# A change to a kernel

A Trainium2 kernel in raw Bass. Each change is traced through the code before it is run; then its result is given, and at the end why.

## The inputs

The reference program's inputs, by name, type and shape:

~~~text
x: float32 [1, 256, 256]
ctx_1024: float32 [1, 4096, 256]
mask_Bx1xS2_bk0: bool [1, 1, 4096]
mask_Bx1xSxS2_bf1: bool [1, 1, 256, 4096]
L0_xattn_W_out: float32 [256, 256]
L0_xattn_scale: float32 []
L0_xattn_log_C: float32 []
L0_attn_w_qkv: float32 [768, 256]
L0_attn_b_qkv: float32 [768]
L0_attn_qn_w: float32 [16]
L0_attn_kn_w: float32 [16]
L0_attn_w_proj: float32 [256, 256]
L0_attn_b_proj: float32 [256]
L0_ffn_weight: float32 [256, 256]
L1_xattn_Wq: float32 [256, 256]
L1_xattn_bq: float32 [256]
L1_xattn_Wk: float32 [256, 256]
L1_xattn_bk: float32 [256]
L1_xattn_Wv: float32 [256, 256]
L1_xattn_bv: float32 [256]
L1_xattn_Wo: float32 [256, 256]
L1_xattn_bo: float32 [256]
L1_attn_Wq: float32 [16, 64, 256]
L1_attn_bq: float32 [16, 64]
L1_attn_Wk: float32 [16, 64, 256]
L1_attn_bk: float32 [16, 64]
L1_attn_Wv: float32 [16, 64, 256]
L1_attn_bv: float32 [16, 64]
L1_attn_proj: float32 [1024, 256]
L1_ffn_g1: float32 [256]
L1_ffn_g2: float32 [256]
L1_ffn_Wq: float32 [256, 256]
L1_ffn_Wkc: float32 [64, 256]
L1_ffn_Wvc: float32 [64, 256]
L1_ffn_Wo: float32 [256, 256]
L1_ffn_Wr: float32 [8, 256]
L1_ffn_expert_bias: float32 [8]
L1_ffn_sW1: float32 [256, 256]
L1_ffn_sW2: float32 [256, 256]
L1_ffn_sW3: float32 [256, 256]
L1_ffn_eW1: float32 [8, 256, 256]
L1_ffn_eW2: float32 [8, 256, 256]
L1_ffn_eW3: float32 [8, 256, 256]
~~~

## The kernel

This version passes the check below. Parts that the changes do not touch are left out, as marked.

~~~python
from contextlib import ExitStack
import numpy as np
import concourse.bass as bass
from concourse import mybir
F32 = mybir.dt.float32
BF16 = mybir.dt.bfloat16
I32 = mybir.dt.int32
U8 = mybir.dt.uint8
ALU = mybir.AluOpType
ACT = mybir.ActivationFunctionType
AX = mybir.AxisListType
P = 128
S = 256
D = 256
S2 = 4096
H = 16
DH = D // H
QT = S // P
KT = D // P
NCH = S2 // P
UNIT_CH = NCH // 2
UNIT_KEYS = UNIT_CH * P
GROUP_CH = 4
GROUPS = UNIT_CH // GROUP_CH
PARTS = 3
MAXROW = 96
LOROW = MAXROW + PARTS
STACK = LOROW + DH
STACK0 = MAXROW + DH
KSPLIT = 1024
SPLITS = S2 // KSPLIT
CBLK = 512
E_T = 8
E_DH = 64
# ... lines 35 to 38 left out
RSQRT_MAGIC = float(0x5F3759DF)
RSQRT_POLY = (0.27406409802012394, (-0.9034915739820695, 1.7067952240054962), (-4.242021545393216, 5.265408709688565))
class Kern:
    def __init__(self, nc, ctx, ins, out):
        self.nc, self.ctx, self.i, self.out = nc, ctx, ins, out
        self.sems = {}
        self.dve_ordered = [0]
        self.pool_ordered = [0]
        self.small_pairs = 0
    def sb(self, name, shape, dt=F32):
        t = self.ctx.enter_context(self.nc.sbuf_tensor("sb_" + name, shape, dt))
        return t
    def sem(self, name):
        if name not in self.sems:
            self.sems[name] = self.ctx.enter_context(self.nc.semaphore(name))
        return self.sems[name]
class Order:
    def __init__(self, eng, sem, count):
        self.eng, self.sem, self.count = eng, sem, count
    def link(self, *several):
        for ins in several:
            self.count[0] += 1
            ins.then_inc(self.sem, 1)
        self.eng.wait_ge(self.sem, self.count[0])
def allocate(k):
    nc = k.nc
    k.kd0 = nc.dram_tensor("k_parts_l0", [8, P // DH, PARTS, DH, KSPLIT], BF16, kind="Internal").ap()
    k.kd1 = nc.dram_tensor("k_parts_l1", [H, PARTS * DH, S2], BF16, kind="Internal").ap()
    k.qd = nc.dram_tensor("q_parts", [2, PARTS, D, S], BF16, kind="Internal").ap()
    k.ps = k.ctx.enter_context(nc.psum_tensor("ps", [P, 8, 512], F32))
    k.x = k.sb("x", [P, QT, D])
    k.ident = k.sb("ident", [P, P])
    k.ident_bf = k.sb("ident_bf", [P, P], BF16)
    k.quad_sum = k.sb("quad_sum", [P, 32])
    k.ones_row = k.sb("ones_row", [1, CBLK])
    k.ln_stats = k.sb("ln_stats", [P, QT, 6])
    k.ln_mv = k.sb("ln_mv", [P, QT, 2])
    k.rs_v = k.sb("rs_v", [P, 64])
    k.rs_y = k.sb("rs_y", [P, 64])
    k.rs_t = k.sb("rs_t", [P, 64])
    k.rs_z = k.sb("rs_z", [P, 64])
    k.rs_w = k.sb("rs_w", [P, 64])
    k.ctx_two = k.sb("ctx_two", [P, KT, CBLK])
    k.xn = k.ctx_two[:, 0, :].rearrange("p (t d) -> p t d", t=QT)
    k.xnT = k.ctx_two[:, 1, :].rearrange("p (t q) -> p t q", t=KT)
    k.o_nat = k.sb("o_nat", [P, QT, D])
    k.oT = k.sb("oT", [P, KT, S])
    k.q_f = k.sb("q_f", [P, KT, S])
    k.q_r = k.sb("q_r", [P, KT, S])
    k.q_p = k.sb("q_p", [P, PARTS, KT, S], BF16)
    k.q_all = k.sb("q_all", [P, H, S], BF16)
    k.q_st = k.sb("q_st", [P, 2, S], BF16)
    k.k_st = k.sb("k_st", [P, 4, UNIT_KEYS], BF16)
    k.v_st = k.sb("v_st", [P, 2, NCH, 32])
    k.v_rows = k.sb("v_rows", [P, NCH, D])
    k.v_proj = k.sb("v_proj", [P, NCH, D])
    k.probs = k.sb("probs", [P, 2, UNIT_KEYS // P, S])
    k.acc_sb = k.sb("acc_sb", [P, 2, S])
    k.rec = k.sb("rec", [P, 2, QT])
    k.keep = k.sb("keep", [P, NCH])
    k.keep_u8 = k.sb("keep_u8", [P, NCH], U8)
    k.l0_scale = k.sb("l0_scale", [P, 1])
    k.x_two = k.sb("x_two", [P, QT, 2 * DH])
    k.l0_logc = k.sb("l0_logc", [P, 1])
    k.cap = k.sb("cap", [P, 1])
    k.neg_cap = k.sb("neg_cap", [P, 1])
    k.b1_k = k.sb("b1_k", [P, KT])
    k.b1_v = k.sb("b1_v", [P, D])
    k.w1_q = k.sb("w1_q", [P, KT, D])
    k.w1_o = k.sb("w1_o", [P, KT, D])
    k.b1_qo = k.sb("b1_qo", [P, 2, D])
    k.any_keep = k.sb("any_keep", [P, QT])
    k.mask_sum = k.sb("mask_sum", [P, QT])
    k.masked_f = k.sb("masked_f", [P, 1])
    k.masked_i = k.sb("masked_i", [1, 1], I32)
    k.m_blk = k.sb("m_blk", [P, 2, QT, S2 // 1024])
    k.m_neg = k.sb("m_neg", [P, 2, QT])
    k.m_res = k.sb("m_res", [P, 2, QT])
    k.m_parts = k.sb("m_parts", [P, 2, QT, PARTS], BF16)
    k.q_m = k.sb("q_m", [P, 2, S], BF16)
# ... lines 119 to 125 stand in the diff
    at = [0]
    def carve(n):
        at[0] += n
        return k.early[:, at[0] - n:at[0]]
    k.w_out0, k.wk1, k.wv1, k.w_ffn0 = [carve(KT * D).rearrange("p (t n) -> p t n", t=KT) for _ in range(4)]
    k.w_qkv0 = carve(KT * 3 * D).rearrange("p (t n) -> p t n", t=KT)
    k.w_proj0 = carve(H // 4 * D)[:, 0:KT * D].rearrange("p (t n) -> p t n", t=KT)
    k.ctx_blk = carve(KT * CBLK).rearrange("p (t n) -> p t n", t=KT)
    k.kd_r = carve(2 * CBLK).rearrange("p (t n) -> p t n", t=2)
    k.kd_bf = carve(PARTS * CBLK).bitcast(BF16).rearrange("p (b s n) -> p b s n", b=2, s=PARTS)
    k.b_qkv0, k.b_proj0 = k.bias_rows[:, 0:3 * D], k.bias_rows[:, 3 * D:4 * D]
    k.e_w = k.early[:, 0:6144].rearrange("p (s t n) -> p s t n", s=3, t=KT)
    k.e_proj = k.early[:, 6144:8192].rearrange("p (t n) -> p t n", t=E_T)
    k.e_bv = k.bias_rows[:, :]
    k.e_bqk = k.sb("e_bqk", [P, 2, E_T])
    k.causal = k.sb("causal", [P, P], BF16)
    k.f_comb = k.sb("f_comb", [P, QT, N_EXP + 1])
    k.f_lg = k.sb("f_lg", [P, QT, N_EXP])
    k.f_rw = k.sb("f_rw", [P, QT, N_EXP])
    k.f_gt = k.sb("f_gt", [P, QT, N_EXP, N_EXP])
    k.f_eq = k.sb("f_eq", [P, QT, N_EXP, N_EXP])
    k.f_low = k.sb("f_low", [P, N_EXP, N_EXP])
    k.f_rank = k.sb("f_rank", [P, QT, N_EXP])
    k.f_sel = k.sb("f_sel", [P, 2, QT, N_EXP])
    k.f_pick = k.sb("f_pick", [P, 2, QT, N_EXP])
    k.f_p = k.sb("f_p", [P, 2, QT])
    k.f_w = k.sb("f_w", [P, 4, QT])
    k.four_mask = k.sb("four_mask", [P, 4])
    k.ones_sq = k.sb("ones_sq", [P, P])
    k.w_qkn = k.sb("w_qkn", [P, 2, DH])
    k.nmax = k.sb("nmax", [P, 2 * H])
    k.sums = k.sb("sums", [P, 2 * H])
    k.inv = k.sb("inv", [P, 2 * H])
    k.w_tern = k.sb("w_tern", [P, KT, D], BF16)
    k.w_sum = k.sb("w_sum", [P, 1])
    k.w_scale = k.sb("w_scale", [P, 1])
    k.w_inv = k.sb("w_inv", [P, 1])
    k.a_scale = k.sb("a_scale", [P, QT])
    k.a_inv = k.sb("a_inv", [P, QT])
    k.a_q = k.sb("a_q", [P, QT, D], BF16)
    k.a_qT = k.sb("a_qT", [P, KT, S], BF16)
    flat = lambda t, dims: t.rearrange(f"p {dims} -> p ({dims})")
    pf = flat(k.probs[:, :, :, :], "b c q")
    k.qk_w = pf[:, 0:1024].rearrange("p (t n) -> p t n", t=QT)
    k.q_four = pf[:, 1024:3072].rearrange("p (e c q) -> p e c q", e=4, c=KT)
    k.o_raw = flat(k.q_p[:, :, :, :], "s t q").bitcast(F32)[:, 0:QT * H * (DH + 1)].rearrange("p (t h c) -> p t h c", t=QT, h=H)
    k.ones_bf = k.q_p.rearrange("p s t q -> p (s t q)")[MAXROW:LOROW, 0:1024]
    k.qk = pf[:, 4096:5120].rearrange("p (t n) -> p t n", t=QT)
    k.qk_sq = pf[:, 5120:6144].rearrange("p (t n) -> p t n", t=QT)
    k.kT_self = pf[:, 6144:6656].rearrange("p (t n) -> p t n", t=KT)
    k.v_self = pf[:, 6656:7680].rearrange("p (t h n) -> p t h n", t=KT, h=H)
    qa = flat(k.q_all[:, :, :], "h q").bitcast(F32)
    k.sp_rows = qa[:, 0:1024].rearrange("p (b e n) -> p b e n", b=2, e=2)
    k.sp_T = qa[:, 1024:2048].rearrange("p (b n) -> p b n", b=2)
    k.e_qT = pf[:, 0:2048].rearrange("p (t q) -> p t q", t=E_T)
    k.e_kT = k.k_st[:, :, :].rearrange("p s n -> p (s n)").bitcast(F32)[:, 0:E_T * S].rearrange("p (t q) -> p t q", q=S)
    k.e_v = pf[:, 4096:6144].rearrange("p (t n) -> p t n", t=KT)
    k.e_oT = pf[:, 6144:8192].rearrange("p (h i c) -> p h i c", h=2 * E_T, c=E_T)
    k.x_ffn = k.o_nat
    k.f_qT = pf[:, 0:512].rearrange("p (t q) -> p t q", t=KT)
    k.f_v = pf[:, 768:896].rearrange("p (t n) -> p t n", t=KT)
    k.f_tanh = pf[:, 1024:2048].rearrange("p (b n) -> p b n", b=2)
    k.f_gate = pf[:, 2048:3072].rearrange("p (b n) -> p b n", b=2)
    k.f_hT = pf[:, 3072:4096].rearrange("p (b t q) -> p b t q", b=2, t=KT)
    fs = vf[:, 6144:8192]
    k.f_wq = fs[:, 0:512].rearrange("p (t n) -> p t n", t=KT)
    k.f_wo = fs[:, 512:1024].rearrange("p (t n) -> p t n", t=KT)
    k.f_wkc = fs[:, 1024:1280].rearrange("p (t n) -> p t n", t=KT)
    k.f_wvc = fs[:, 1280:1408].rearrange("p (t n) -> p t n", t=KT)
    k.f_wr = fs[:, 1408:1424].rearrange("p (t n) -> p t n", t=KT)
    k.f_g = fs[:, 1424:1428].rearrange("p (s t) -> p s t", s=2)
    k.f_be = fs[:, 1428:1436]
    vp = k.v_proj[:, :, :].rearrange("p c d -> p (c d)")
    place = [vp[:, n * 512:(n + 1) * 512] for n in range(16)] + [vf[:, n * 512:(n + 1) * 512] for n in range(11)]
    k.f_exp = [[place[3 * e + w].rearrange("p (t n) -> p t n", t=KT) for w in range(3)] for e in range(N_EXP + 1)]
    k.v_pairs = vf.rearrange("p (g c n) -> p g c n", g=H // 2, c=NCH)
    rows0 = vp[:, 0:2048].bitcast(BF16)
    k.q_rows = rows0[:, 0:QT * (H - 2) * STACK0].rearrange("p (h c) -> p h c", c=STACK0)
    k.q_two = rows0[:, QT * (H - 2) * STACK0:QT * H * STACK0].rearrange("p (h c) -> p h c", c=STACK0)
    k.x_rest = flat(k.q_f[:, :, :], "t q")[:, 0:QT * (D - 2 * DH)].rearrange("p (t n) -> p t n", t=QT)
# ... lines 206 to 251 left out
def load_q_stack(k, sp, layer):
    stored, loaded = k.sem("q_stored"), k.sem("q_loaded")
    sp.wait_ge(stored, 16 * PARTS)
    rows = [(r * DH, r // 2) for r in range(2 * PARTS)] + [(LOROW, 0)]
    for row, p in rows:
        sp.dma_start(k.q_all[row:row + DH, :, :],
                     k.qd[layer, p].rearrange("(h d) q -> d h q", d=DH)).then_inc(loaded, 16)
    assert len(rows) == Q_LOADS
def load_k_unit(k, sp, kd, h, half, slot, loaded):
    ks = slice(half * UNIT_KEYS, (half + 1) * UNIT_KEYS)
    for r in range(PARTS):
        sp.dma_start(k.k_st[2 * DH * r:2 * DH * (r + 1), slot, :], kd[h, 0:2 * DH, ks]).then_inc(loaded, 16)
    sp.dma_start(k.k_st[LOROW:STACK, slot, :], kd[h, 2 * DH:3 * DH, ks]).then_inc(loaded, 16)
# ... lines 265 to 285 left out
def load_block(k, eng, n, blk):
    eng.dma_start(blk[:, n % 3], k.i["ctxT_blocks"][n]).then_inc(k.sem(f"ctxT_in{n % 3}"), 16)
# ... lines 288 to 293 left out
def first_unit(k, h, half):
    if h < 4:
        s = 4 * half + h % 2
        return k.kd0[h // 2, s:s + 3:2]
    return k.kd0[2:4, 4 * half + h - 4]
def late_unit(k, h, half):
    return k.kd0[FIRST_LATE + 2 * half:FIRST_LATE + 2 * half + 2, h - 8]
def load_k0_unit(k, sp, unit, slot, loaded):
    rows = unit.rearrange("b s d n -> (s d) b n")
    dst = k.k_st[:, slot, :].rearrange("p (b n) -> p b n", n=KSPLIT)
    for r in range(PARTS):
        sp.dma_start(dst[2 * DH * r:2 * DH * (r + 1)], rows[0:2 * DH]).then_inc(loaded, 16)
    sp.dma_start(dst[MAXROW:STACK0], rows[2 * DH:3 * DH]).then_inc(loaded, 16)
def split_rows0(k, link, src, dst, done):
# ... lines 308 to 316 left out
    v.tensor_copy(dst[:, :, MAXROW:STACK0], one(0))
    v.tensor_copy(pair(2), twice).then_inc(done, 1)
def stage_cross0(k):
# ... lines 320 to 325 left out
    k_in = [k.sem(f"a_k_in{j}") for j in range(4)]
# ... lines 327 to 330 left out
    blk = late[:, PARTS * KSPLIT:2 * PARTS * KSPLIT].rearrange("p (b n) -> p b n", n=KSPLIT)
# ... lines 332 to 335 left out
    def first_slot(eng, fold, row, part):
        eng.dma_start(k.k_st[row:row + DH, 0, fold * KSPLIT:(fold + 1) * KSPLIT],
# ... lines 338 to 345 left out
    with nc.Block() as block:
        @block.sync
        def _(sp):
            ctx_blocks = i["ctxT"].rearrange("(t p) n -> p t n", p=P)
            def load_first(it, j):
                load_k0_unit(k, sp, first_unit(k, 2 * it + j // 2, j % 2), j, k_in[j])
            def load_late(it, j):
                load_k0_unit(k, sp, late_unit(k, 2 * it + j // 2, j % 2), j, k_in[j])
# ... lines 354 to 357 left out
            def store_kd1(it, j):
                sp.wait_ge(s["kd_split"], 2 * it + j + 1)
                for p in (1, 2, 0):
                    sp.dma_start(k.kd1[8 * j:8 * j + 8, p * DH:(p + 1) * DH, bass.ds(sp.snap(it * CBLK), CBLK)],
# ... lines 362 to 381 left out
            load_block(k, sp, 0, blk)
# ... lines 383 to 388 left out
            for fold in range(2):
                first_slot(sp, fold, MAXROW, 2)
# ... lines 391 to 394 left out
            load_block(k, sp, 1, blk)
# ... lines 396 to 402 left out
            load_block(k, sp, 2, blk)
            store_block(1)
            next_pair(1)
            load_block(k, sp, 3, blk)
# ... lines 407 to 412 left out
            load_block(k, sp, 4, blk)
# ... lines 414 to 421 left out
            load_block(k, sp, 5, blk)
            for n in (2, 3):
                sp.wait_ge(k.sem(f"k0_stored{n % 2}"), blocks_stored(n))
            for j in range(4):
# ... lines 426 to 432 left out
                if j < 2:
                    load_block(k, sp, 6 + j, blk)
# ... lines 435 to 454 left out
        def _(pool):
# ... lines 456 to 470 left out
            def stage(it, b):
# ... lines 472 to 477 left out
                g.tensor_copy(k.q_st[0:STACK0, b, :], k.q_all[0:STACK0, h, :]).then_inc(s["staged"], 1)
# ... lines 479 to 484 left out
        def _(act):
# ... lines 486 to 494 left out
            a.activation(parts[:, 0, 0], blk[:, 0], ACT.Copy).then_inc(s["first_hi"], 1)
# ... lines 496 to 498 left out
            a.activation(parts[:, 0, 1], blk[:, 0], ACT.Copy).then_inc(s["first_mid"], 1)
# ... lines 500 to 506 left out
            a.activation(k.q_st[0:STACK0, :, :].rearrange("p b q -> p (b q)"), turned(1)[:, 0:2 * S], ACT.Copy).then_inc(s["q_first"], 1)
# ... lines 508 to 524 left out
        def _(pe):
# ... lines 526 to 538 left out
            def qk(it, j, g, first):
# ... lines 540 to 545 left out
                elif g == 0:
                    pe.wait_ge(k_in[j], 16 * K_LOADS * (it if j == 0 else it + 1))
# ... lines 548 to 552 left out
                for c in range(GROUP_CH):
                    n = GROUP_CH * g + c
                    last = t.matmul(out[:, c, :], k.k_st[0:STACK0, j, n * P:(n + 1) * P], k.q_st[0:STACK0, j // 2, :],
# ... lines 556 to 607 left out
            def body(it, first, fresh=False):
                for j in range(4):
                    pit, pj = (it - 1, 3) if j == 0 else (it, j - 1)
                    for g, cs in enumerate([[], [0, 1], [2], [3]]):
                        qk(it, j, g, first)
                        for c in cs:
                            if not (first and j == 0):
                                pv(pit, pj, c, fresh if j == 0 else first)
# ... lines 616 to 622 left out
                    if not first:
                        project(it, j, False, fresh)
# ... lines 625 to 652 left out
        def _(dve):
# ... lines 654 to 703 left out
            def split_block(n):
                x, out = blk[:, n % 3], parts[:, n % 2]
# ... lines 706 to 715 left out
            def turned_to_stack(n):
                h0 = 2 if n == 0 else 4 * n
                dve.wait_ge(s["q_turned"], n + 2)
                v.tensor_copy(k.q_all[0:STACK0, h0:4 * n + 4, :].rearrange("p h q -> p (h q)"),
# ... lines 720 to 723 left out
            v.tensor_tensor(blk[:, 0], blk[:, 0], parts[:, 0, 0], ALU.subtract).then_inc(s["first_res"], 1)
# ... lines 725 to 727 left out
            scaled_rows(k.x_two, slice(0, 2 * DH))
            dve.wait_ge(s["first_mid"], 1)
            v.tensor_tensor(parts[:, 0, 2], blk[:, 0], parts[:, 0, 1], ALU.subtract).then_inc(k.sem("k0_split"), 1)
# ... lines 731 to 736 left out
            scaled_rows(k.x_rest, slice(2 * DH, D))
# ... lines 738 to 906 left out
def stage_self0(k):
    nc = k.nc
    vec, sc, t = nc.vector, nc.scalar, nc.tensor
    quad = lambda h: slice(32 * (h // 2 % 4), 32 * (h // 2 % 4) + 32)
    half = lambda h: slice(64 * (h // 4 % 2), 64 * (h // 4 % 2) + 64)
    att = Small(k, [((h, h + 4), q) for h0 in (0, 2, 8, 10) for q in range(QT) for h in (h0, h0 + 1)], False,
                q_of=lambda h, q: k.q_four[half(h), h % 4, h // 8, q * P:(q + 1) * P],
                k_of=lambda h, nk: k.kT_self[half(h), h // 8, 0:nk],
# ... lines 915 to 918 left out
    with nc.Block() as block:
        @block.sync
        def _(sp):
            sp.dma_start(k.mask_u8, k.i["mask_Bx1xSxS2_bf1"].rearrange("a b (t p) n -> p (a b t) n", p=P)).then_inc(k.sem("d_mask_in"), 16)
            for h in range(2):
                for piece in range(3):
                    load_k1_piece(k, sp, h, h, piece, k.sem(f"d_k_in{h}{piece}"))
            sp.dma_start(k.k_st[MAXROW:LOROW, :, :].rearrange("p s (a b) -> p (s a) b", b=1024),
# ... lines 927 to 988 left out
                sc.activation(k.q_four[:, e].rearrange("p c q -> p (c q)"), k.ps[:, 0, :], ACT.Copy, scale=k.four_mask[:, e:e + 1]).then_inc(k.sem("b_qkT_in"), 1)
            small_act(k, act, att)
        @block.vector
        def _(dve):
            link = Order(dve, k.sem("dve_order"), k.dve_ordered).link
            dve.wait_ge(k.sem("a_oT_ps"), 2)
            vec.tensor_copy(k.oT[:, 1, :], k.ps[:, 0, 0:S]).then_inc(k.sem("a_oT"), 1)
            dve.wait_ge(k.sem("a_y"), 1)
            link(vec.tensor_tensor(k.x[:, :, :], k.x[:, :, :], k.ps[:, 6:8, 0:D], ALU.add))
            layer_norm(k, dve, link, k.x, k.xn, k.sem("a_xn"))
            dve.wait_ge(k.sem("a_xnT_ps"), 1)
            vec.tensor_copy(k.xnT[:, :, :].rearrange("p c q -> p (c q)"), k.ps[:, 2, :]).then_inc(k.sem("a_xnT"), 1)
            vec.tensor_scalar(k.w_qkn[:, 0, :], k.w_qkn[:, 0, :], 1.0 / np.sqrt(DH), None, ALU.mult).then_inc(k.sem("b_w"), 1)
            dve.wait_ge(k.sem("c_w_total"), 1)
            link(vec.tensor_scalar(k.w_scale[:, :], k.ps[:, 1, 0:1], 1.0 / (D * D), 1e-8, ALU.mult, ALU.add))
            link(vec.reciprocal(k.w_inv[:, :], k.w_scale[:, :]))
            link(vec.tensor_scalar(k.w_ffn0[:, :, :], k.w_ffn0[:, :, :], k.w_inv[:, 0:1], ROUND, ALU.mult, ALU.add))
            link(vec.tensor_scalar(k.w_ffn0[:, :, :], k.w_ffn0[:, :, :], -ROUND, 1.0, ALU.add, ALU.min))
            link(vec.tensor_scalar(k.w_tern[:, :, :], k.w_ffn0[:, :, :], -1.0, None, ALU.max))
            for q in range(QT):
                dve.wait_ge(k.sem("b_qk"), q + 1)
                vec.tensor_tensor(k.qk[:, q, :], k.ps[:, 3 + q, :], k.b_qkv0[:, 0:2 * D], ALU.add).then_inc(k.sem("b_qk_rows"), 1)
            for q in range(QT):
                dve.wait_ge(k.sem("b_sq"), q + 1)
                link(vec.tensor_reduce(k.rs_v[:, 2 * H * q:2 * H * (q + 1)], k.qk_sq[:, q, :].rearrange("p (h d) -> p h d", d=DH), AX.X, ALU.add))
            link(vec.tensor_scalar(k.rs_v[:, :], k.rs_v[:, :], 1.0 / DH, 1e-6, ALU.mult, ALU.add))
            rsqrt(k, link, 64)
            for q in range(QT):
                heads = lambda a: a[:, q, :].rearrange("p (h d) -> p h d", d=DH)
                dve.wait_ge(k.sem("b_qk_w"), q + 1)
                vec.tensor_tensor(heads(k.qk), heads(k.qk_w), k.rs_y[:, 2 * H * q:2 * H * (q + 1)].unsqueeze(2).to_broadcast([P, 2 * H, DH]),
                                  ALU.mult).then_inc(k.sem("b_qkn"), 1)
            dve.wait_ge(k.sem("d_bias"), QT)
            vec.tensor_reduce(k.masked_f[:, :], k.mask_sum[:, :], AX.X, ALU.add).then_inc(k.sem("d_masked_sum"), 1)
            dve.wait_ge(k.sem("b_v"), 1)
            dve.wait_ge(k.sem("b_v_z"), 1)
            for e in range(2):
                of_par = lambda a: a.rearrange("p (j e d) -> p j e d", e=2, d=DH)[:, :, e, :]
                vec.tensor_tensor(k.v_self.rearrange("p t (j e) n -> p t j (e n)", e=2)[:, :, :, 48 * e:48 * e + DH],
                                  k.ps[:, 5, :].rearrange("p (t j e d) -> p t j e d", t=QT, e=2, d=DH)[:, :, :, e, :],
                                  of_par(k.b_qkv0[:, 2 * D:3 * D]).unsqueeze(1).to_broadcast([P, QT, H // 2, DH]), ALU.add).then_inc(k.sem("b_v_in"), 1)
            dve.wait_ge(k.sem("b_qkT"), 1)
            vec.tensor_copy(k.kT_self[:, :, :].rearrange("p t n -> p (t n)"), k.ps[:, 1, :]).then_inc(k.sem("b_qkT_in"), 1)
            for e in range(2, 4):
                vec.tensor_scalar(k.q_four[:, e].rearrange("p c q -> p (c q)"), k.ps[:, 2, :], k.four_mask[:, e:e + 1], None, ALU.mult).then_inc(k.sem("b_qkT_in"), 1)
            link(vec.tensor_scalar(k.any_keep[:, :], k.mask_sum[:, :], MASKED * (S2 - 0.5), 1.0 / np.sqrt(DH), ALU.is_gt, ALU.mult))
            dve.wait_ge(k.sem("d_total"), 1)
            vec.tensor_scalar(k.masked_i[:, :], k.ps[0:1, 6, 0:1], 0.0, None, ALU.is_lt).then_inc(k.sem("d_masked"), 1)
            small_dve(k, dve, att)
            dve.wait_ge(k.sem("small_out"), att.base + len(att.pairs))
            vec.tensor_copy(k.oT[:, :, :].rearrange("p c q -> p (c q)"), k.ps[:, 4, :]).then_inc(k.sem("b_oT"), 1)
            link(vec.tensor_tensor(k.x[:, :, :], k.x[:, :, :], k.b_proj0.unsqueeze(1).to_broadcast([P, QT, D]), ALU.add))
def split_rows1(vec, link, src, dst, done):
    n = dst.shape[1]
    pair = lambda m: dst[:, :, 2 * m * DH:2 * (m + 1) * DH].rearrange("p h (r c) -> p h r c", r=2)
    one = lambda m: dst[:, :, 2 * m * DH:2 * m * DH + DH]
    twice = src.unsqueeze(2).to_broadcast([P, n, 2, DH])
    link(vec.tensor_copy(pair(0), twice))
    link(vec.tensor_tensor(src, src, one(0), ALU.subtract))
    link(vec.tensor_copy(pair(1), twice))
    link(vec.tensor_tensor(src, src, one(1), ALU.subtract))
    link(vec.tensor_copy(dst[:, :, LOROW:STACK], one(0)))
    vec.tensor_copy(pair(2), twice).then_inc(done, 1)
K_LOADS1 = PARTS + 1
QUARTER = S2 // 4
PIECES1 = ((0, QUARTER), (QUARTER, QUARTER), (UNIT_KEYS, UNIT_KEYS))
def load_k1_piece(k, sp, h, b, piece, loaded):
    key0, n = PIECES1[piece]
    src = k.kd1[h, :, key0:key0 + n]
    dst = k.k_st[:, 2 * b + key0 // UNIT_KEYS, key0 % UNIT_KEYS:key0 % UNIT_KEYS + n]
    for r in range(PARTS):
        sp.dma_start(dst[2 * DH * r:2 * DH * (r + 1), :], src[0:2 * DH, :]).then_inc(loaded, 16)
    sp.dma_start(dst[LOROW:STACK, :], src[2 * DH:3 * DH, :]).then_inc(loaded, 16)
def stage_cross1(k):
    nc = k.nc
    groups = 2 * GROUPS
    units = 2 * groups
    n_m = QT * S2 // 1024
    M_AHEAD = 2
    ACC_BANK, M_BANK, FIRST_BANK = 3, 4, 4
# ... lines 1069 to 1075 stand in the diff
    s = {n: k.sem("d_" + n) for n in (
        "scores", "exp", "pv", "q_staged", "v_staged", "m_scores", "m_read", "m_neg", "m_ops", "m_parts",
        "m_turned", "m_rows", "acc_copied", "sel", "rec", "o_read", "rows", "copies", "q_turned", "q_first", "q_stack")}
    k_in = [[k.sem(f"d_k_in{b}{n}") for n in range(3)] for b in range(2)]
    qm_in = [k.sem(f"d_qm_in{b}") for b in range(2)]
    def scores_bank(u):
        return k.ps[:, SCORE_BANKS[u], :].rearrange("p (c q) -> p c q", q=S)
    def turned(n):
        return k.ps[0:STACK, n, :].bitcast(BF16)
    def pairs_of_heads(eng, body):
        body(0, True, False)
        with eng.Fori(1, H // 2 - 1) as it:
            body(it, False, False)
        body(H // 2 - 1, False, True)
    sums_of_parts = k.ps[:, SUM_BANK, 0:32 * QT].rearrange("p (q n) -> p q n", q=QT)
    def m_banks(idx):
        return slice(M_BANK + 2 * (idx % 2), M_BANK + 2 * (idx % 2) + 2)
    def m_beside(it, b, n, last):
        if n < n_m - M_AHEAD:
            exists, head, idx = not (last and b == 1), ((it, 1) if b == 0 else (it + 1, 0)), M_AHEAD + n
        else:
            exists, head, idx = not last, (it + 1, b), M_AHEAD + n - n_m
        return (head[0], head[1], idx) if exists else None
    with nc.Block() as block:
# ... lines 1100 to 1110 stand in the diff
                for b in range(2):
                    sp.wait_ge(s["m_read"], n_m * 2 * it + n_m * (b - 1))
                    load_q(2 * it + b, b)
# ... lines 1114 to 1121 stand in the diff
            link = Order(pool, k.sem("pool_order"), k.pool_ordered).link
            link(g.memset(k.v_st[:, :, :, :], 0.0))
            link(g.memset(k.v_st[:, :, :, DH], 1.0))
            def stage(h, b, fresh):
                if not fresh:
                    pool.wait_ge(s["scores"], units * h - units)
                    g.tensor_copy(k.q_st[0:STACK, b, :], k.q_all[0:STACK, h, :]).then_inc(s["q_staged"], 1)
                    pool.wait_ge(s["pv"], groups * h - groups)
                g.tensor_copy(k.v_st[:, b, :, 0:DH], k.v_proj[:, :, bass.ds(h * DH, DH)]).then_inc(s["v_staged"], 1)
            def m_parts(h, b):
                ops = 3 * h
                neg, res, out = k.m_neg[:, b], k.m_res[:, b], k.m_parts[:, b]
                pool.wait_ge(s["m_neg"], h + 1)
                g.tensor_tensor(out[:, :, 0], neg, k.ones_sq[:, 0:QT], ALU.mult).then_inc(s["m_ops"], 1)
                pool.wait_ge(s["m_ops"], ops + 1)
                g.tensor_tensor(res, neg, out[:, :, 0], ALU.subtract).then_inc(s["m_ops"], 1)
                pool.wait_ge(s["m_ops"], ops + 2)
                g.tensor_tensor(out[:, :, 1], res, k.ones_sq[:, 0:QT], ALU.mult).then_inc(s["m_ops"], 1)
                pool.wait_ge(s["m_ops"], ops + 3)
                g.tensor_tensor(out[:, :, 2], res, out[:, :, 1], ALU.subtract).then_inc(s["m_parts"], 1)
            stage(0, 0, True)
            stage(1, 1, True)
            pool.wait_ge(s["rows"], 1 + QT)
            split_rows1(g, link, q_rest, k.q_rows1[:, FIRST_ROWS:], s["copies"])
            m_parts(0, 0)
            m_parts(1, 1)
            pool.wait_ge(s["q_stack"], H // 4)
            with pool.Fori(1, H // 2) as it:
                stage(2 * it, 0, False)
                m_parts(2 * it, 0)
                stage(2 * it + 1, 1, False)
                m_parts(2 * it + 1, 1)
        @block.scalar
        def _(act):
            sc = nc.scalar
            act.wait_ge(s["q_turned"], 1)
            sc.activation(k.q_st[0:STACK, :, :].rearrange("p b q -> p (b q)"), turned(FIRST_BANK)[:, 0:2 * S], ACT.Copy).then_inc(s["q_first"], 1)
            for n in range(H // 4):
                h0 = 2 if n == 0 else 4 * n
                act.wait_ge(s["q_turned"], n + 2)
                sc.activation(k.q_all[0:STACK, h0:4 * n + 4, :].rearrange("p h q -> p (h q)"), turned(n)[:, (h0 - 4 * n) * S:4 * S], ACT.Copy
                              ).then_inc(s["q_stack"], 1)
            def body(it, first, last):
                for b in range(2):
                    h = 2 * it + b
                    if not (first and b == 0):
                        copy_acc(h - 1, 1 - b)
                    for u in range(units):
                        act.wait_ge(s["scores"], units * h + u + 1)
                        if u % 2 == 0 and not (first and b == 0):
                            act.wait_ge(s["pv"], groups * h - groups + u // 2 + 1)
                        sc.activation(probs[:, u // 2, 2 * (u % 2):2 * (u % 2) + 2, :], scores_bank(u), ACT.Exp).then_inc(s["exp"], 1)
                        if u == 2 and not (first and b == 0):
                            copy_out(h - 1)
                    if not (last and b == 1):
                        m_rows(h + 1, 1 - b, first and b == 0)
            def m_rows(h, b, fresh=False):
                act.wait_ge(s["m_turned"], h + 1)
                if fresh:
                    act.wait_ge(s["q_first"], 1)
                else:
                    act.wait_ge(s["q_staged"], h - 1)
                sc.activation(k.q_st[MAXROW:LOROW, b, :], k.ps[MAXROW:LOROW, TURN_BANK, 0:S], ACT.Copy).then_inc(s["m_rows"], 1)
            def copy_acc(h, b):
                act.wait_ge(s["pv"], groups * h + groups)
                sc.activation(k.acc_sb[:, b, :], k.ps[:, ACC_BANK, 0:S], ACT.Copy).then_inc(s["acc_copied"], 1)
            def copy_out(h):
                act.wait_ge(s["sel"], h + 1)
                sc.activation(k.o_raw[:, :, bass.ds(h, 1), :], sums_of_parts[:, :, 0:DH + 1].unsqueeze(2), ACT.Copy).then_inc(s["o_read"], 1)
            m_rows(0, 0, True)
            pairs_of_heads(act, body)
            copy_acc(H - 1, 1)
        @block.tensor
        def _(pe):
            t = nc.tensor
            def turn_first():
                for h in range(2):
                    for q in range(QT):
                        last = t.transpose(turned(FIRST_BANK)[:, (h * QT + q) * P:(h * QT + q + 1) * P],
                                           k.q_rows1[:, q * 2 + h, :], k.ident_bf[:, :])
                last.then_inc(s["q_turned"], 1)
            def turn(n):
                pe.wait_ge(s["copies"], 1)
                for h in range(4):
                    if 4 * n + h < 2:
                        continue
                    for q in range(QT):
                        last = t.transpose(turned(n)[:, (h * QT + q) * P:(h * QT + q + 1) * P],
                                           k.q_rows1[:, FIRST_ROWS + q * (H - 2) + 4 * n + h - 2, :], k.ident_bf[:, :])
                last.then_inc(s["q_turned"], 1)
# ... lines 1212 to 1239 stand in the diff
                h = 2 * it + b
                pe.wait_ge(s["m_parts"], h + 1)
                if not begin:
                    pe.wait_ge(s["exp"], units * h - 2)
                for q in range(QT):
                    last = t.matmul(k.ps[MAXROW:LOROW, TURN_BANK, q * P:(q + 1) * P], k.m_parts[:, b, q, :], k.ident_bf[:, :],
                                    start=True, stop=True)
                last.then_inc(s["m_turned"], 1)
            def qk(it, b, u, masked, first):
                h, j = 2 * it + b, 2 * b + u // groups
                if u == 0:
                    pe.wait_ge(s["m_rows"], h + 1)
                if u in (0, 4, 8):
                    pe.wait_ge(k_in[b][u // 4], 16 * K_LOADS1 * (it + 1))
                if u == 5 and not (first and b == 0):
                    pe.wait_ge(s["o_read"], h)
                elif u in BEFORE and (u > 1 or not (first and b == 0)):
                    pe.wait_ge(s["exp"], units * h + BEFORE[u] + 1)
                out = scores_bank(u)
                for c in range(2):
                    ch = 2 * (u % groups) + c
                    last = t.matmul(out[:, c, :], k.k_st[0:STACK, j, ch * P:(ch + 1) * P], k.q_st[0:STACK, b, :],
                                    start=True, stop=not masked)
                    if masked:
                        ch = 2 * u + c
                        for q in range(QT):
                            last = t.matmul(out[:, c, q * P:(q + 1) * P], k.mask_bias[:, q, ch * P:(ch + 1) * P],
                                            k.ident_bf[:, :], start=False, stop=(q == QT - 1))
                last.then_inc(s["scores"], 1)
            def pv(h, b, g, first):
                pe.wait_ge(s["exp"], units * h + 2 * g + 2)
                if g == 0:
                    pe.wait_ge(s["v_staged"], h + 1)
                    if not first:
                        pe.wait_ge(s["acc_copied"], h)
                for m in range(GROUP_CH):
                    last = t.matmul(k.ps[32 * m:32 * m + 32, ACC_BANK, 0:S], k.v_st[:, b, GROUP_CH * g + m, :], probs[:, g, m, :],
                                    start=(g == 0), stop=(g == groups - 1))
                last.then_inc(s["pv"], 1)
            def sel(h, b, at_end=False):
                pe.wait_ge(s["acc_copied"], h + 1)
                pe.wait_ge(s["exp"], units * H if at_end else units * h + units + 1)
                for q in range(QT):
                    last = t.matmul(sums_of_parts[:, q, :], k.acc_sb[:, b, q * P:(q + 1) * P], k.quad_sum[:, :], start=True, stop=True)
                last.then_inc(s["sel"], 1)
            def all_heads(masked):
                keep_busy(k, 4, 6, D)
                pe.wait_ge(k.sem("c_aq"), 1)
                o = k.ps[:, 2, :].bitcast(BF16)
                for q in range(QT):
                    for c in range(KT):
                        last = t.transpose(o[:, c * S + q * P:c * S + (q + 1) * P], k.a_q[:, q, c * P:(c + 1) * P], k.ident_bf[:, :])
                last.then_inc(k.sem("c_aqT_ps"), 1)
                pe.wait_ge(k.sem("c_aqT"), 1)
                rows_linear(k, k.a_qT, KT, k.w_tern, None, 3, k.sem("c_y"))
                keep_busy(k, 5, 6)
                pe.wait_ge(k.sem("c_xn"), QT)
                transpose_rows(k, k.xn, 2, k.sem("c_xnT_ps"))
                pe.wait_ge(k.sem("c_xnT"), 1)
                rows_linear(k, k.xnT, KT, k.w1_q, None, 3, k.sem("d_q"))
                keep_busy(k, 2, 6)
                pe.wait_ge(s["rows"], 1)
                turn_first()
                for idx in range(n_m):
                    m_scores(0, 0, idx, masked, True, True)
                    if idx in (4, 6):
                        turn(idx - 4)
                        turn(idx - 3)
                for idx in range(M_AHEAD):
                    m_scores(0, 1, idx, masked, True, True)
                pe.wait_ge(s["q_stack"], H // 4)
                m_turn(0, 0, True)
                def body(it, first, last):
                    for b in range(2):
                        h = 2 * it + b
                        behind = not (first and b == 0)
                        def m_next(n):
                            at = m_beside(it, b, n, last)
                            if at:
                                m_scores(*at, masked, first)
# ... lines 1320 to 1325 left out
                        qk(it, b, 0, masked, first)
                        qk(it, b, 1, masked, first)
                        qk(it, b, 2, masked, first)
# ... lines 1329 to 1332 left out
                        qk(it, b, 3, masked, first)
                        qk(it, b, 4, masked, first)
                        qk(it, b, 5, masked, first)
                        pv(h, b, 0, not behind)
                        pv(h, b, 1, not behind)
                        qk(it, b, 6, masked, first)
                        m_next(4)
                        m_next(5)
                        qk(it, b, 7, masked, first)
                        qk(it, b, 8, masked, first)
                        qk(it, b, 9, masked, first)
                        pv(h, b, 2, not behind)
                        pv(h, b, 3, not behind)
                        qk(it, b, 10, masked, first)
                        qk(it, b, 11, masked, first)
                        m_next(6)
                        m_next(7)
                        qk(it, b, 12, masked, first)
                        qk(it, b, 13, masked, first)
                        pv(h, b, 4, not behind)
                        pv(h, b, 5, not behind)
                        qk(it, b, 14, masked, first)
                        qk(it, b, 15, masked, first)
# ... lines 1356 to 1363 left out
            masked = pe.value_load(k.masked_i[0:1, 0:1], min_val=0, max_val=1)
            with pe.If(masked):
# ... lines 1366 to 1369 left out
        def _(dve):
            v = nc.vector
            link = Order(dve, k.sem("dve_order"), k.dve_ordered).link
            def m_read(h, b, idx):
                blk, q = divmod(idx, QT)
                dve.wait_ge(s["m_scores"], n_m * h + idx + 1)
                v.tensor_reduce(k.m_blk[:, b, q, blk:blk + 1], k.ps[:, m_banks(idx), :].rearrange("p b n -> p (b n)"), AX.X, ALU.max
# ... lines 1377 to 1415 left out
            link(v.memset(k.q_rows1[:, :, MAXROW:LOROW], 0.0))
# ... lines 1417 to 1422 left out
            split_rows1(v, link, k.x_two.rearrange("p t (h d) -> p (t h) d", d=DH), k.q_rows1[:, 0:FIRST_ROWS], s["rows"])
            for ins in scaled(q_rest.rearrange("p (t h) d -> p t (h d)", t=QT), 2 * DH, D):
                ins.then_inc(s["rows"], 1)
            for idx in range(n_m):
                m_read(0, 0, idx)
            m_all(0, 0)
            for idx in range(M_AHEAD):
                m_read(1, 1, idx)
# ... lines 1431 to 1441 left out
def load_late_weights(k, sp):
# ... lines 1443 to 1453 left out
    for half in range(2):
        sp.dma_start(k.f_wkc[:, :, half * E_DH:(half + 1) * E_DH],
# ... lines 1456 to 1475 left out
def stage_self1(k):
# ... lines 1477 to 1479 left out
    half = lambda h: slice(E_DH * (h % 2), E_DH * (h % 2) + E_DH)
    two_banks = lambda n: k.ps[:, 2 * (n % 2):2 * (n % 2) + 2, 0:S]
    turned = lambda n: k.ps[:, 6 + n % 2, :]
    causal = Small(k, by_two(2 * E_T), True,
                   q_of=lambda h, q: k.e_qT[half(h), h // 2, q * P:(q + 1) * P],
                   k_of=lambda h, nk: k.e_kT[half(h), h // 2, 0:nk],
# ... lines 1486 to 1488 left out
    latent = Small(k, by_two(F_H), False,
                   q_of=lambda h, q: k.f_qT[half(h), h // 2, q * P:(q + 1) * P],
                   k_of=lambda h, nk: k.e_kT[half(h), 0, 0:nk],
                   v_of=lambda h, c: k.f_v[:, c, :],
                   out_of=lambda h, q, r: k.ps[half(h), 4, (h // 2) * S + q * P:(h // 2) * S + (q + 1) * P],
# ... lines 1494 to 1506 left out
    with nc.Block() as block:
# ... lines 1508 to 1531 left out
        def _(pe):
# ... lines 1533 to 1535 left out
            for n, (w, m) in enumerate(jobs):
                if n >= 4:
                    wait_evacuated(pe, n)
                if w < 2:
                    for half in range(2):
                        tile = 2 * m + half
                        for c in range(KT):
                            last = t.matmul(k.ps[:, 4 + n % 4, half * S:(half + 1) * S], k.e_w[:, w, c, tile * P:(tile + 1) * P],
                                            k.xnT[:, c, :], start=(c == 0), stop=(c == KT - 1))
                else:
                    cols = slice((m % 2) * 512, (m % 2 + 1) * 512)
# ... lines 1547 to 1623 left out
        def _(act):
            for n in by_act:
                w, m = jobs[n]
                act.wait_ge(k.sem("e_job"), n + 1)
                for half in range(2):
                    tile = 2 * m + half
                    ins = sc.activation(k.e_kT[:, tile, :], k.ps[:, 4 + n % 4, half * S:(half + 1) * S],
# ... lines 1631 to 1651 left out
        def _(dve):
# ... lines 1653 to 1655 left out
            for n in by_dve:
                w, m = jobs[n]
                dve.wait_ge(k.sem("e_job"), n + 1)
                if w == 0:
                    for half in range(2):
                        ins = v.tensor_scalar(k.e_qT[:, 2 * m + half, :], k.ps[:, 4 + n % 4, half * S:(half + 1) * S],
                                              k.e_bqk[:, 0, 2 * m + half:2 * m + half + 1], 1.0 / np.sqrt(E_DH), ALU.add, ALU.mult)
                else:
                    cols = slice((m % 2) * 512, (m % 2 + 1) * 512)
# ... lines 1665 to 1762 left out
def lay_out(inputs):
# ... lines 1764 to 1779 left out
    for n, c in (("bq", "cols"), ("bk", "cols"), ("bv", "row")):
# ... lines 1781 to 1806 left out
~~~

## The check

Each version is built for the chip and then run in the instruction-level simulator with its race detector on. The run must end, and the outputs must be finite and agree with the reference within bounds. A version can fail by a data race, a semaphore race, a deadlock, NaN or inf, wrong values, a read of memory that it has not written, or a refusal by the build. The simulator fills memory that was never written with NaN and refuses most reads of bytes that still belong to an earlier tile.

## Change 1, to the kernel above

~~~diff
--- before.py
+++ after.py
@@ -119,7 +119,6 @@
     vf = k.v_rows[:, :, :].rearrange("p c d -> p (c d)")
     k.mask_bias = vf[:, 0:4096].bitcast(BF16).rearrange("p (t n) -> p t n", t=QT)
     k.q_rows1 = vf[:, 4096:6144].bitcast(BF16)[:, 0:QT * H * STACK].rearrange("p (h c) -> p h c", c=STACK)
-    k.k_m = vf[:, 4096:6144].bitcast(BF16).rearrange("p (b n) -> p b n", b=2)
     k.mask_u8 = vf[:, 4096:6144].bitcast(U8).rearrange("p (t n) -> p t n", t=QT)
     k.early = k.sb("early", [P, 8192])
     k.bias_rows = k.sb("bias_rows", [P, 4 * D])
@@ -1069,7 +1068,6 @@
     SCORE_BANKS = (0, 1, 2) + tuple((u + 1) % 3 for u in range(3, units))
     SUM_BANK, TURN_BANK = 0, 2
     BEFORE = {0: -2, 1: -1, 3: 1, 4: 2} | {u: u - 3 for u in range(6, units)}
-    HALF_ROWS = 64
     FIRST_ROWS = 2 * QT
     q_rest = k.xn.rearrange("p t d -> p (t d)")[:, 0:QT * (H - 2) * DH].rearrange("p (h d) -> p h d", d=DH)
     probs = k.probs[:, :, :, :].rearrange("p b (g c) q -> p (b g) c q", c=GROUP_CH)
@@ -1100,11 +1098,7 @@
         @block.sync
         def _(sp):
             def load_q(h, b):
-                for row in (0, HALF_ROWS):
-                    sp.dma_start(k.q_m[row:row + HALF_ROWS, b, :], k.q_all[0:HALF_ROWS, h, :]).then_inc(qm_in[b], 16)
-            def load_k_m(h, b):
-                for row in (HALF_ROWS, HALF_ROWS + 2 * DH):
-                    sp.dma_start(k.k_m[row:row + 2 * DH, b, :], k.kd1[h, 0:2 * DH, UNIT_KEYS:S2]).then_inc(qm_in[b], 16)
+                sp.dma_start(k.q_m[0:MAXROW, b, :], k.q_all[0:MAXROW, h, :]).then_inc(qm_in[b], 16)
             load_late_weights(k, sp)
             sp.wait_ge(s["q_stack"], H // 4)
             with sp.Fori(1, H // 2) as it:
@@ -1114,8 +1108,6 @@
                     for piece in range(3):
                         sp.wait_ge(s["scores"], 2 * units * it - 2 * units + units * b + (4, 8, 16)[piece])
                         load_k1_piece(k, sp, 2 * it + b, b, piece, k_in[b][piece])
-                        if piece == 0:
-                            load_k_m(2 * it + b, b)
         @block.gpsimd
         def _(pool):
             g = nc.gpsimd
@@ -1212,28 +1204,24 @@
             def m_scores(it, b, idx, masked, first, begin=False):
                 h = 2 * it + b
                 blk, q = divmod(idx, QT)
-                fresh = first and h < 2
+                rows = k.q_st if first and h < 2 else k.q_m
                 if idx == 0 and begin:
                     pe.wait_ge(s["q_first"], 1)
-                    pe.wait_ge(k_in[b][2], 16 * K_LOADS1)
                 elif idx == 0:
-                    pe.wait_ge(qm_in[b], 64 * it)
-                if idx % 4 == 0:
-                    pe.wait_ge(k_in[b][idx // 4], 16 * K_LOADS1 * (it + 1))
+                    pe.wait_ge(qm_in[b], 16 * it)
+                if idx in (0, 2, 4):
+                    pe.wait_ge(k_in[b][idx // 2], 16 * K_LOADS1 * (it + 1))
                 if not (begin and b == 0 and idx < 2):
                     pe.wait_ge(s["m_read"], n_m * h + idx - 1)
                 out = k.ps[:, m_banks(idx), :]
-                key, qs = slice(blk * 512, (blk + 1) * 512), slice(q * P, (q + 1) * P)
-                if fresh:
-                    for half in range(2):
-                        last = t.matmul(out[:, half, :], k.q_st[0:MAXROW, b, qs], k.k_st[0:MAXROW, 2 * b + half, key],
-                                        start=True, stop=not masked)
-                else:
-                    t.matmul(out[:, 0, :], k.q_m[0:HALF_ROWS, b, qs], k.k_st[0:HALF_ROWS, 2 * b, key], start=True, stop=not masked)
-                    last = t.matmul(out[:, 1, :], k.q_m[HALF_ROWS:P, b, qs], k.k_m[HALF_ROWS:P, b, key], start=True, stop=not masked)
+                qs = slice(q * P, (q + 1) * P)
+                for half in range(2):
+                    key = slice(blk % 2 * 1024 + half * 512, blk % 2 * 1024 + half * 512 + 512)
+                    last = t.matmul(out[:, half, :], rows[0:MAXROW, b, qs], k.k_st[0:MAXROW, 2 * b + blk // 2, key],
+                                    start=True, stop=not masked)
                 if masked:
                     for half in range(2):
-                        key0 = half * UNIT_KEYS + blk * 512
+                        key0 = blk * 1024 + half * 512
                         last = t.matmul(out[:, half, :], k.ident_bf[:, :], k.mask_bias[:, q, key0:key0 + 512], start=False, stop=True)
                 last.then_inc(s["m_scores"], 1)
             def m_turn(it, b, begin=False):
~~~

### Trace

1. The diff, hunk by hunk.
- Hunk 1 drops the view `k.k_m` over `vf[:, 4096:6144]`. `q_rows1` and `mask_u8` keep that region.
- Hunk 2 drops `HALF_ROWS`.
- Hunk 3 makes `load_q` one DMA of rows 0 to 95 from `q_all` into `q_m`, +16 on `qm_in[b]`, and drops `load_k_m`.
- Hunk 4 drops the `load_k_m` call after piece 0.
- Hunk 5 rewrites `m_scores`: the choice of q rows, the `qm_in` threshold, the `k_in` waits, the key slices, the stack depth (64 to 96 rows for later heads) and the mask offsets.

2. Constants. UNIT_CH = 16, UNIT_KEYS = 2048, GROUPS = 4, `groups` = 8, `units` = 16, QT = 2, `n_m` = 2 * 4096 / 1024 = 8, K_LOADS1 = 4, MAXROW = 96, STACK = 115. PIECES1 puts keys 0..1023 and 1024..2047 in slot 2b, and 2048..4095 in slot 2b+1.

3. Do the new key slices match the mask and the coverage? blk 0 reads slot 2b, keys 0:512 and 512:1024. blk 1 reads 1024:1536 and 1536:2048 of the same slot. blk 2 and blk 3 read slot 2b+1 at 0:1024 and 1024:2048, which are global keys 2048..4095. `key0 = blk * 1024 + half * 512` gives 0, 512, 1024 and so on up to 3584 for the same columns, and 3584 + 512 = 4096 stays inside. All 4096 keys are covered once per q. `m_read` stores one maximum per blk, and `m_blk` has S2 // 1024 = 4 columns. The coverage is complete.

4. Does each read wait for its piece? The code is `if idx in (0, 2, 4)` then `k_in[b][idx // 2]`. idx 0 (blk 0) waits piece 0, idx 2 (blk 1) waits piece 1, and idx 4 (blk 2) waits piece 2. idx 6 (blk 3) reads piece 2 again, already awaited in queue order. The threshold is 64 * (it + 1). The loads in `stage_self0` give 64 per semaphore for heads 0 and 1, and each trip `it` of the sync loop adds 64, so trip 1 gives 128. The removed begin wait on `k_in[b][2]` covered the old read of slot 2b+1 at idx 0. That slot is now first read at idx 4, behind its own wait. For head 1, idx 0 and 1 come from the begin calls and idx 2 onward from body 0, with the waits on pieces 1 and 2 still met.

5. Count on `qm_in[b]`. Loads happen for it = 1..7, one DMA each of +16. The wait `16 * it` gives 16 at it = 1, 64 at it = 4 and 112 at it = 7. Before, the two q halves and two k halves made 64 per trip. Can two loads in flight fill one count? The next `load_q` on b waits `m_read >= 8 * (2it + b - 1)`, which is all eight reads of head h-2. Those follow score matmuls that followed the earlier full count, so only one load is in flight per semaphore. The full-16 rule of the Trainium skill's DMA page holds.

6. Which rows are read? `rows = k.q_st if first and h < 2 else k.q_m`. In body 0, heads 0 and 1 take `q_st`, written through `q_first`, and the begin calls wait that. Head 2 in the first body has h = 2 and takes `q_m`. In the Fori, `first` is False, so the comparison on the register value is not reached. `q_m` rows 0..95 are filled from `q_all[0:MAXROW]`, after sync waits `q_stack >= 4`, when all four groups are written. No row above 95 is read. `q_st` rows 96..98, written by ScalarE's `m_rows`, stay disjoint.

7. Overwriting of `q_st` by `stage`: head 2 waits `scores >= 16`, head 3 waits 32. All `m_scores` of heads 0 and 1 are issued before those heads' qk are finished, and the TensorE page has matmuls complete in program order. The old contents are finished with by then.

8. Overwriting of `k_st` now matters more, because `m_scores` reads slot 2b+1 for every head. For head h the sync queue waits `m_read >= 8(h-1)`, then pieces wait `scores` at 16(h-2) + 4, + 8 and + 16. For h = 2: m_read 8, so all max reads of head 0 are over; scores 4, 8, 16, so qk of units 0..3, 4..7 and 8..15 have finished. For h = 9: m_read 64, scores 116, 120, 128. For h = 15: m_read 112, scores 212, 216, 224. Both kinds of reader of the slot are closed before its piece is written.

9. Could TensorE wait for a piece whose load waits for later TensorE work? This is the strongest candidate, since idx 4 now needs piece 2, released only after 16 units of head h-2. `m_beside` places idx 0 and 1 of head h in head h-2 (n = 6, 7, after qk 11); they need piece 0 (released at unit 4 of h-2) and `load_q`. idx 2..7 come in head h-1. Piece 1 was released at unit 8 of h-2, and piece 2 at unit 16 of h-2, so every release precedes head h-1 wherever the left-out `m_next` lines stand inside it. First trip: head 2's idx 4 in head 1 needs scores 16, complete after head 0. Last: head 15's idx 4 in head 14 needs scores 224, which is 14 heads, all issued.

10. Does the sync queue's own order block anything? Head 3's `load_q` stands behind head 2's piece 2 (scores 16) and needs m_read 16, meaning head 1's reads, whose last score (n = 5) is issued in head 0. Head 3's idx 0 is in head 1 after qk 11, when scores 20 is already signalled. Next, head 4 stands behind head 3's piece 2 (scores 32) and is needed in head 2 after qk 11. m_read 24 needs head 2's last score, issued in head 1. No cycle forms.

11. Semaphore reuse on `k_in`: piece n of the next trip is issued only after scores whose qk waited the current count at u = 0, 4, 8. The new earlier waits in `m_scores` come before those on the same queue, so a later increment cannot satisfy them first.

12. PSUM banks: `m_banks` alternates 4,5 and 6,7 and the wait `m_read >= 8h + idx - 1` covers idx - 2. Head 2, idx 0: 15 reads, including head 1's idx 6. Each half writes one 512-column fp32 bank with `start=True`; the mask matmul adds to the same columns. This is unchanged and sound under the PSUM page's rule that two groups open at once in the same bank and quadrant cannot both use `start=True`.

13. Operands: bf16 stationary [96, 128] and moving [96, 512], both starting at partition 0, which is legal. The DMA copies 96 partitions to 96.

14. Values: rows 0..95 hold each q part twice against K's hi and mid parts three times over, by `split_rows1` and `load_k1_piece`. The later heads now use q parts 0, 1 and 2 instead of 0 and 1, so the maximum is at least as accurate; heads 0 and 1 already used this depth.

15. Removed names: no printed line still uses `k_m`, `HALF_ROWS` or `load_k_m`. The left-out ranges cannot be checked. Dropping writes to the `q_rows1` region leaves only fewer accesses there.

16. Weighing. No fault was found. The riskiest new access is the read of `k_st` slot 2b+1 at idx 4..7 for later heads. Arrival is closed by `pe.wait_ge(k_in[b][idx // 2], ...)`, and overwriting by the `m_read` wait together with the piece's `scores` wait. The forecast is that the version passes.

Verdict before the run: it passes the check (chance of passing: 93 in 100).

### Result

The version passed the check. It also gave the right result on a Trainium2 chip.

## Why change 1 passed

A near version deadlocked:

~~~text
DeadlockException: Deadlock detected!
simulate(): machine quiescent with 20 timeline(s) still parked — deadlock:
  core 0 I-2614: parked on SemWait { wait: SyncWait { sync_type: semaphore, id: 187, ant_name: Some("d_scores"), wait_mode: sem_ge_imm, wait_value: Some(13), wait_reg: None }, receive_overhead_ns: 8 }
  core 0 I-4650: parked on SemWait { wait: SyncWait { sync_type: semaphore, id: 153, ant_name: Some("d_k_in02"), wait_mode: sem_ge_imm, wait_value: Some(128), wait_reg: None }, receive_overhead_ns: 12 }
[cut]
~~~

From that version to this one:

~~~diff
--- before.py
+++ after.py
@@ -1208,20 +1208,19 @@
                 if idx == 0 and begin:
                     pe.wait_ge(s["q_first"], 1)
-                    pe.wait_ge(k_in[b][2], 16 * K_LOADS1)
                 elif idx == 0:
                     pe.wait_ge(qm_in[b], 16 * it)
-                    pe.wait_ge(k_in[b][2], 16 * K_LOADS1 * (it + 1))
-                if idx % 4 == 0:
-                    pe.wait_ge(k_in[b][idx // 4], 16 * K_LOADS1 * (it + 1))
+                if idx in (0, 2, 4):
+                    pe.wait_ge(k_in[b][idx // 2], 16 * K_LOADS1 * (it + 1))
                 if not (begin and b == 0 and idx < 2):
                     pe.wait_ge(s["m_read"], n_m * h + idx - 1)
                 out = k.ps[:, m_banks(idx), :]
-                key, qs = slice(blk * 512, (blk + 1) * 512), slice(q * P, (q + 1) * P)
+                qs = slice(q * P, (q + 1) * P)
                 for half in range(2):
-                    last = t.matmul(out[:, half, :], rows[0:MAXROW, b, qs], k.k_st[0:MAXROW, 2 * b + half, key],
+                    key = slice(blk % 2 * 1024 + half * 512, blk % 2 * 1024 + half * 512 + 512)
+                    last = t.matmul(out[:, half, :], rows[0:MAXROW, b, qs], k.k_st[0:MAXROW, 2 * b + blk // 2, key],
                                     start=True, stop=not masked)
                 if masked:
                     for half in range(2):
-                        key0 = half * UNIT_KEYS + blk * 512
+                        key0 = blk * 1024 + half * 512
                         last = t.matmul(out[:, half, :], k.ident_bf[:, :], k.mask_bias[:, q, key0:key0 + 512], start=False, stop=True)
                 last.then_inc(s["m_scores"], 1)
~~~

The place most likely to break was how early head `h`'s maximum scores need keys that arrive late. `m_next(6)` and `m_next(7)` of head h-2 issue idx 0 and 1 of head h, after only 12 units of head h-2. Piece 2 of head h is loaded only once `scores` reaches 16(h-2) + 16.

The near version paired slots `2 * b + half` at every idx, so idx 0 had to wait for `k_in[b][2]`. In head 0, TensorE parked in head 2's idx 0 on `d_k_in02` at 16 * 4 * 2 = 128. With units 0 to 11 issued, a `d_scores` wait for 13 stays parked; likely it is ScalarE's `units * h + u + 1` at u = 12. The load that would bring 128 likely waits in the sync queue for scores 16, a wait that the cut message does not print.

Here the slot is `2 * b + blk // 2`, so idx 0 and 1 read only piece 0, released at scores 4. `k_in[b][idx // 2]` asks for piece 2 at idx 4, inside head h-1, after all 16 units of head h-2 are issued. The deciding rule comes from the code: a wait must not precede, on its queue, the matmuls whose increments release its load. The message shows the violation.

The trace in hindsight. The forecast was right. Step 9 decided it: it set piece 2's release at unit 16 of head h-2 against idx 0 and 1 standing after qk 11, and placed idx 4 in head h-1. That is the near version's cycle, avoided. Step 10 closed the sync queue's own order with sound counts. Step 9 leaned on left-out `m_next` lines only for their place within the head, and step 15 left unseen uses of the removed names open; the passing build settles the latter. The simulator pass shows no deadlock, and the separate chip run gave the right result.

To carry over. When a change alters which key pieces an early-issued score reads, compare the piece it waits for with the count that releases that piece's load, and check that the matmuls making that count are issued earlier on the same queue.
